# A change to a kernel

A Trainium2 kernel in raw Bass. Each change is traced through the code before it is run; then its result is given, and at the end why.

## The inputs

From the reference program:

~~~python
kernel_name = 'mk_decoder_postln_d2_seqx_r4_a55b09'
~~~

The reference program's inputs, by name, type and shape:

~~~text
x: float32 [4, 1024, 256]
ctx_1024: float32 [4, 77, 256]
L0_attn_rel_pos: float32 [1]
L0_attn_Wq: float32 [256, 256]
L0_attn_Wk: float32 [256, 256]
L0_attn_Wv: float32 [256, 256]
L0_attn_Wo: float32 [256, 256]
L0_xattn_W_out: float32 [256, 256]
L0_xattn_b_out: float32 [256]
L0_ffn_router_w: float32 [256, 64]
L0_ffn_router_b: float32 [64]
L0_ffn_w1: float32 [64, 256, 64]
L0_ffn_b1: float32 [64, 64]
L0_ffn_w2: float32 [64, 64, 256]
L0_ffn_b2: float32 [64, 256]
L0_ffn_sw1: float32 [2, 256, 512]
L0_ffn_sb1: float32 [2, 512]
L0_ffn_sw2: float32 [2, 512, 256]
L0_ffn_sb2: float32 [2, 256]
L1_attn_w_q: float32 [64, 256]
L1_attn_w_k: float32 [64, 256]
L1_attn_w_v: float32 [64, 256]
L1_attn_w_o: float32 [256, 64]
L1_attn_gate: float32 [1]
L1_attn_memory: float32 [64, 64]
L1_attn_memory_norm: float32 [64]
L1_xattn_W_q: float32 [256, 256]
L1_xattn_W_k: float32 [256, 256]
L1_xattn_W_v: float32 [256, 256]
L1_xattn_W_o: float32 [256, 256]
L1_xattn_b_o: float32 [256]
L1_ffn_router_w: float32 [8, 256]
L1_ffn_w_gate: float32 [8, 512, 256]
L1_ffn_w_up: float32 [8, 512, 256]
L1_ffn_w_down: float32 [8, 256, 512]
~~~

## The kernel

This version passes the check below. Parts that the changes do not touch are left out, as marked.

~~~python
from contextlib import ExitStack
import numpy as np
import concourse.bass as bass
from concourse import mybir
F32 = mybir.dt.float32
ALU = mybir.AluOpType
ACT = mybir.ActivationFunctionType
AX = mybir.AxisListType
P = 128
NB, SEQ, DM = 4, 1024, 256
NT = NB * SEQ
KC = DM // P
# ... lines 13 to 16 left out
RH, RD = 8, 32
MEM = 64
STEPS = SEQ // P
# ... lines 20 to 23 left out
K0 = 8
R0 = P
QUADS0 = -(-(NT * K0 // R0 + E0 - 1) // 4)
ROWS0 = 4 * QUADS0 * R0
CLEAR = 16
UNITS = ES * HS // P
# ... lines 30 to 35 left out
class Banks:
    def __init__(self, jobs, rings, uses):
        self.place, turn = {}, {r: 0 for r in rings}
        for job, ring in jobs:
            k = rings[ring][turn[ring] % len(rings[ring])]
            turn[ring] += 1
            self.place[job] = (k, uses.get(k, 0))
            uses[k] = uses.get(k, 0) + 1
def take(nc, sems, name):
    sems.append(nc.alloc_semaphore(name))
# ... lines 46 to 56 left out
class SharedExperts:
    def __init__(self, nc, ctx, sems):
        def sb(name, shape):
            return ctx.enter_context(nc.sbuf_tensor(f"shared_{name}", shape, F32))
        self.wide = ctx.enter_context(nc.psum_tensor("wide", [P, 4, 512], F32))
# ... lines 62 to 67 left out
    def load_rows(self, sp, src_t, s):
        for b in range(NB):
            at = b * SEQ + s * P
            sp.dma_start(self.sx[:, s % 2, :, b * P:(b + 1) * P],
                         src_t[:, at:at + P].rearrange("(c p) n -> p c n", p=P)).then_inc(self.sx_in[s % 2], 16)
# ... lines 73 to 103 left out
        self.eng, self.link = eng, link
    def __call__(self, ins):
        self.link.n += 1
        ins.then_inc(self.link.sem, 1)
        self.eng.wait_ge(self.link.sem, self.link.n)
class Rest:
    def __init__(self, nc, ctx, link):
        self.nc, self.link, self.begun = nc, link, False
        self.ones = ctx.enter_context(nc.sbuf_tensor("rest_ones", [P, 2, NB], F32))
    def __call__(self, pool):
        step = Step(pool, self.link)
        if not self.begun:
            self.begun = True
# ... lines 117 to 123 stand in the diff
        for stage, ahead, part in sequence:
# ... lines 125 to 137 stand in the diff
        out.append(job)
        for _ in range(behind.get(job, 0)):
            out.append(("unit", unit, 0))
            unit += 1
    assert unit == UNITS
    return out
def with_late(order):
    behind = [("x0t", 0, 1), ("sig", 0, 0), ("tri", 0, 1), ("num", 0, 1), ("ct", 0, 0), ("wo", 0, 1)]
    for i in range(4):
        behind += [("q", i, 1), ("mx", i, 1), ("mx", i, 3), ("num", i + 1, 1)]
    out = []
    for job in order:
        out.append(job)
        if job in behind:
            out.append(("late", STEPS * K0 + 1 - len(behind) + behind.index(job), 0))
    return out
# ... lines 154 to 169 stand in the diff
    ("ln2", 3, 0), ("put", 4, 0), ("lqk", 1, 0), ("mx", 2, 0), ("lv", 1, 0), ("sig", 1, 0), ("x2t", 3, 0),
    ("mx", 2, 1), ("x2t", 3, 1), ("kvt", 1, 0), ("rt", 3, 0), ("mx", 2, 2), ("tri", 1, 0), ("tri", 1, 1),
    ("mx", 2, 3), ("num", 1, 0), ("num", 1, 1), ("top", 3, 0), ("mt", 2, 0), ("up", 1, 0),
    ("sc", 2, 0), ("ct", 1, 0), ("x0t", 0, 0), ("x0t", 0, 1),
    ("sc", 2, 1), ("wo", 1, 0), ("wo", 1, 1), ("pv", 2, 0),
    ("sc", 2, 2), ("ln1", 1, 0), ("pv", 2, 1), ("sc", 2, 3), ("pv", 2, 2), ("pv", 2, 3),
]
def attention_phase(nc, sems, shared, layer, d, src, src_t, dst, dst_t, experts, prefetch, lists, slots, weights, page_ends,
# ... lines 178 to 184 stand in the diff
    E = experts
    R, K = (R0, K0) if first else (R1, K1)
    TS = NB * P
    with ExitStack() as ctx:
        def sb(name, shape, dt=F32):
            return ctx.enter_context(nc.sbuf_tensor(f"{name}_{layer}", shape, dt))
        def sem(name):
            return take(nc, sems, f"{name}_{layer}")
        wide = units.wide
        psum = {k: ctx.enter_context(nc.psum_tensor(f"bank{k}_{layer}", [P, 512], F32)) for k in range(4)}
        psum["w"] = wide
        ident = sb("ident", [P, P])
        head_mask = sb("head_mask", [P, P // XD])
# ... lines 198 to 204 left out
        wout = sb("wout", [P, KC, DM])
# ... lines 206 to 213 left out
        x1t = sb("x1t", [P, KC, TS])
        z2 = [sb("z2", [P, NB, DM])]
# ... lines 216 to 227 left out
        x2t = sb("x2t", [P, KC, TS])
# ... lines 229 to 233 left out
        before = sb("before", [P, P])
# ... lines 235 to 240 left out
        late = sb("late", [P, NB, E])
        chosen = sb("chosen", [P, NB, E])
        counts = sb("counts", [P, NB + 1, E])
        place = sb("place", [P, NB, E])
        slot = sb("slot", [P, NB, K])
        if first:
# ... lines 247 to 249 left out
            wo = sb("wo", [P, KC, DM])
# ... lines 251 to 255 left out
            b2 = sb("b2", [E, DM])
            sb2 = sb("sb2", [P, 2, DM])
            qk = units.sw1[:].rearrange("p c (a n) -> p (c a) n", a=2)
            v, kr = (units.sx[:, k].rearrange("p c (b n) -> p (c b) n", b=2) for k in range(2))
            prob = spare[:, 0:4096].rearrange("p (h n) -> p h n", h=2)
            z2 = [spare[:, n:n + 1024].rearrange("p (b n) -> p b n", b=NB) for n in (7168, 6144)] + z2
            zero = sb("zero", [P, DM])
# ... lines 263 to 266 left out
            x2s = sb("x2s", [P, NB, DM])
            rest = sb("rest", [P, NB, E])
            cw = sb("cw", [P, NB, E])
            cwt = sb("cwt", [E, TS])
            qt = x1t
        else:
            xt, qt = (units.sw2[:].rearrange("p (k c n) m -> p k c (n m)", k=2, c=KC)[:, k] for k in range(2))
            wlin = sb("wlin", [P, KC, 3, MEM])
            wo = sb("wo", [P, DM])
# ... lines 276 to 285 left out
            sig = sb("sig", [P, 2, 2, P])
# ... lines 287 to 295 left out
            x2 = units.sw1[:].rearrange("p k (b n) -> p k b n", b=NB)
# ... lines 297 to 300 left out
        full, free = shared.full, shared.free
# ... lines 302 to 305 left out
        xt_in = [sem(f"xt_in{k}") for k in range(2)] if first else None
# ... lines 307 to 309 left out
        x1b_done = sem("x1b_done")
        x2_done = sem("x2_done")
# ... lines 312 to 314 left out
        sent_rows = [sem(f"sent_rows{k}") for k in range(1 if first else 2)]
        mask_done = sem("mask_done")
        slot_done = sem("slot_done")
        scattered = [sem(f"scattered{k}") for k in range(3 if first else 2)]
        if first:
            cw_done = sem("cw_done")
            sent_cols = sem("sent_cols")
            sent_place, sent_cw = sem("sent_place"), sem("sent_cw")
            blank = [sem(f"blank{i}") for i in range(STEPS)]
# ... lines 324 to 327 left out
        def filled(eng, job):
            k, use = plan.place[job]
            eng.wait_ge(full[k], use + 1)
            return psum[k]
        def emptied(eng, job):
            k, use = plan.place[job]
            eng.wait_ge(free[k], use + 1)
        def empties(ins, job):
            ins.then_inc(free[plan.place[job][0]], 1)
        def col(t):
            return t.rearrange("(c p) n -> p c n", p=P)
        def blanks(i):
            most = [(NB * P * K0 * (n + 1) // R0 + E - 1) // CLEAR + 1 for n in range(STEPS)]
            return range(most[i - 1] if i else 0, most[i])
        def clearing(n):
            if n < 3:
                return [(0, at) for at in blanks(0)[n * 2:(n + 1) * 2]]
            return [(n - 2, at) for at in blanks(n - 2)] if n - 2 < STEPS else []
        loads = [(ident[:], d["ident"]), (head_mask[:], d["head_mask"]), (causal[:], d["causal"]),
                 (wout[:], col(d["wout"])), (bout[:], d["bout"]), (router[:], col(d["router"])),
                 (before[:], d["before"]), (ones_sq[:], d["ones_sq"]),
                 (ctx_t, d["ctx_t"].rearrange("b (c p) n -> p b c n", p=P))]
        if first:
            loads += [(wqk[:, :, 0:DM], col(d["wq"])), (wqk[:, :, DM:], col(d["wk"])), (wv[:], col(d["wv"])),
                      (wo[:], col(d["wo"])), (scale_qk[:, 0:2], d["decay_q"]), (decay_s[:], d["decay_s"]),
                      (block_mask[:], d["block_mask"]),
                      (router_b[:], d["router_b"].broadcast_to([P, E])), (b2[:], d["b2"]),
                      (sb2[:], d["sb2"]),
                      (ctx_rows, d["ctx"].rearrange("b k n -> k b n"))]
        else:
# ... lines 358 to 360 left out
            for h in range(2):
                rows_h = slice(h * MEM, (h + 1) * MEM)
                loads += [(wo[rows_h], d["wo1"]), (memory[rows_h, 0:MEM], d["memory"]),
# ... lines 364 to 370 left out
        def _(sp):
            def load(i):
                span = slice(i * P, (i + 1) * P)
                if kept:
                    of_rows, count = kept[i]
                    sp.wait_ge(of_rows, count)
                sp.dma_start(x[:, i % 2], src[:, span, :].rearrange("b s n -> s b n")).then_inc(x_in[i % 2], 16)
            def load_t(i):
                span = slice(i * P, (i + 1) * P)
                if first:
                    for b in range(NB):
                        sp.dma_start(xt[:, i % 2, :, b * P:(b + 1) * P],
                                     src_t[b, :, span].rearrange("(c p) n -> p c n", p=P)).then_inc(xt_in[i % 2], 16)
            begin_here(sp)
            load(0)
            load_t(0)
            for dst_ap, src_ap in loads:
                sp.dma_start(dst_ap, src_ap).then_inc(consts, 16)
            load(1)
            load_t(1)
            prefetch(sp, 0)
# ... lines 392 to 452 stand in the diff
                sp.wait_ge(sent_cols, 64 * STEPS)
                sp.wait_ge(sent_place, 16 * STEPS)
                sp.wait_ge(sent_cw, 16 * STEPS)
        @block.gpsimd
        def _(pool):
            step = Step(pool, shared.pool_step)
            def norm_scale(which, i):
                var, mean = mv[:, which, :, 1], mv[:, which, :, 0]
                pool.wait_ge(mv_done[which], 2 * (i + 1))
                step(nc.gpsimd.tensor_tensor(rs[:, which, 0], var, eps[:], ALU.add))
                nc.gpsimd.tensor_tensor(rs[:, which, 2], mean, minus[:], ALU.mult)
                step(nc.gpsimd.tensor_tensor(rs[:, which, 1], rs[:, which, 0], half[:], ALU.pow))
# ... lines 465 to 471 left out
            if first:
                nc.gpsimd.memset(zero[:], 0.0).then_inc(pool_ready, 1)
            pool.wait_ge(pool_ready, POOL_READY - (2 if first else 0))
            if not first:
                for n in range(LATE, LATE + 3):
                    late_on_pool(pool, n)
            pool.wait_ge(consts, 16 * len(loads))
            if first:
                for n in range(ES):
                    nc.gpsimd.tensor_tensor(b2[:], b2[:], sb2[0:E, n], ALU.add).then_inc(pool_ready, 1)
                    pool.wait_ge(pool_ready, POOL_READY - 1 + n)
            for stage, i, part_no in order:
                if stage == "late":
# ... lines 485 to 490 stand in the diff
                    nc.gpsimd.tensor_tensor(x1b[:, i % ahead], x[:, i % 2], bout[:].unsqueeze(1).broadcast_to([P, NB, DM]), ALU.add)\
                        .then_inc(x1b_done, 1)
# ... lines 493 to 510 stand in the diff
                        if b == 2:
                            pool.wait_ge(scattered[i % 2], 16 * (NB * K1 * (i // 2) + b * K1))
                        for k in range(K1):
                            pool.indirect_dma_start(
                                out=lists, out_offset=bass.IndirectOffsetOnAxis(ap=slots[:, b, i, k:k + 1], axis=0),
                                in_=x2[:, i % 2, b, :], in_offset=None).then_inc(scattered[i % 2], 16)
            if first:
                pool.wait_ge(blank[STEPS - 1], 16 * len(blanks(STEPS - 1)))
        @block.scalar
        def _(act):
            def move(out, in_, job):
                empties(nc.scalar.activation(out, in_, ACT.Copy), job)
# ... lines 523 to 526 left out
            for job in order:
                stage, i, p = job
                pair = slice(2 * p, 2 * p + 2)
                if stage == "unit":
                    units.activate(nc, act, i, wide[:, 0])
                if stage in ("v", "kt"):
                    ps = filled(act, job)
                    move((v if stage == "v" else kr)[:, pair], ps[:].rearrange("p (b n) -> p b n", b=2), job)
                if stage == "mix":
                    ps = filled(act, job)
                    move(ot[:, :, p * 2 * P:(p + 1) * 2 * P], ps[:].rearrange("p (c n) -> p c n", c=KC), job)
                if stage in ("x0t", "x1t", "x2t"):
                    out = {"x0t": xt, "x1t": x1t, "x2t": x2t}[stage]
                    ps = filled(act, job)
                    if stage == "x2t" and first and i:
                        act.wait_ge(sent_cols, 64 * i)
                    move(out[:, :, p * 2 * P:(p + 1) * 2 * P].rearrange("p c (b n) -> p b c n", b=2),
                         ps[:].rearrange("p (b c n) -> p b c n", b=2, c=KC), job)
                if stage == "lqk":
                    if i:
                        act.wait_ge(sig_done, i)
                    ps = filled(act, job)
                    nc.scalar.activation(grow[:, 0], ps[:], ACT.Exp)
                    empties(nc.scalar.activation(grow[:, 1], ps[:], ACT.Relu), job)
                if stage == "lv":
                    move(vt[:], filled(act, job)[:, 0:2 * P], job)
                if stage == "kvt":
                    ps = filled(act, job)
                    nc.scalar.activation(sigk[:], ps[:, 0:NB * MEM].rearrange("p (b n) -> p b n", b=NB), ACT.Copy)
                    move(v[:, :, 0:MEM], ps[:, NB * MEM:].rearrange("p (b n) -> p b n", b=NB), job)
                if stage == "ct":
                    move(combt[:], filled(act, job)[:, 0:2 * P], job)
                if stage == "q":
                    move(qt[:, p], filled(act, job)[:], job)
                if stage == "mt":
                    move(peak_t[:], filled(act, job)[:], job)
                if stage == "sc":
                    ps = filled(act, job)
                    empties(nc.scalar.activation(pt[0:CTX, p % 2].rearrange("k (j n) -> k j n", j=4), ps[0:CTX],
                                                 ACT.Exp, scale=score_scale), job)
                if stage == "rt":
                    act.wait_ge(lg_done, i + 1)
                    nc.scalar.activation(ex[:], lg[:], ACT.Exp).then_inc(ex_done, 1)
                if stage == "cwt":
                    ps = filled(act, job)
                    move(cwt[:], ps[0:E], job)
                if stage == "ln1":
# ... lines 574 to 577 left out
                if stage == "ln2":
                    act.wait_ge(rstd[1], i + 1)
                    if not first and i >= 2:
                        act.wait_ge(scattered[i % 2], 16 * NB * K1 * (i // 2))
                        act.wait_ge(sent_rows[i % 2], 16 * (i // 2))
                    for b in range(NB):
                        nc.scalar.activation(z2[i % 3][:, b] if first else x2[:, i % 2, b], z2[i % len(z2)][:, b], ACT.Identity,
                                             bias=rs[:, 1, 3, b:b + 1], scale=rs[:, 1, 1, b:b + 1])\
                            .then_inc(x2_done, 1)
        @block.vector
        def _(dve):
            step = Step(dve, shared.dve_step)
# ... lines 590 to 594 left out
            def norm_sums(which, job, z, residual):
                stage, i, p = job
                if first or stage == "wout":
                    of = slice(2 * p, 2 * p + 2)
                    numbers = (2 * p, 2 * p + 1)
                else:
                    of = slice(p, NB, 2)
                    numbers = (p, p + 2)
                ps = filled(dve, job)
# ... lines 604 to 667 left out
            for job in order:
# ... lines 669 to 730 left out
                if stage == "wout":
                    dve.wait_ge(x1b_done, i + 1)
                    ago = 3 if first else 1
                    if i >= ago:
                        dve.wait_ge(x2_done, NB * (i + 1 - ago))
                        if first:
                            emptied(dve, ("b2", i - ago, 1))
                            filled(dve, ("x2t", i - ago, 1))
                            dve.wait_ge(scattered[i % 3], 16 * NB * K0 * (i // 3))
# ... lines 740 to 774 left out
                if stage == "top" and first:
# ... lines 776 to 780 left out
                    if i:
                        dve.wait_ge(sent_cw, 16 * i)
                    nc.vector.tensor_tensor(cw[:], rest[:], tsum[:, 1].unsqueeze(2).broadcast_to([P, NB, E]),
                                            ALU.mult).then_inc(cw_done, 1)
# ... lines 785 to 789 left out
                if stage == "top" and not first:
# ... lines 791 to 797 left out
                    nc.vector.tensor_tensor(weights[:, :, i, :], top8[:, :, 0:K1],
                                            tsum[:, 1].unsqueeze(2).broadcast_to([P, NB, K1]), ALU.mult)
# ... lines 800 to 805 left out
                if stage == "rank":
                    ps = filled(dve, job)
# ... lines 808 to 822 left out
                    if first and i:
                        dve.wait_ge(sent_place, 16 * i)
                    nc.vector.tensor_tensor(place[:], ranks, base[:].unsqueeze(1).broadcast_to([P, NB, E]), ALU.add)
                    empties(nc.vector.tensor_tensor(late[:], ranks, book[:, 3].unsqueeze(1)
                                                    .broadcast_to([P, NB, E]), ALU.is_ge), job)
# ... lines 828 to 831 left out
                    step(nc.vector.tensor_tensor(late[:], late[:], book[:, 2].unsqueeze(1)
                                                 .broadcast_to([P, NB, E]), ALU.mult))
                    step(nc.vector.tensor_tensor(place[:], place[:], late[:], ALU.add))
                    if first:
                        step(nc.vector.tensor_tensor(place[:], place[:], chosen[:], ALU.mult))
                        for b in range(NB):
                            ins = nc.vector.max(slot[:, b], place[:, b])
                        step(ins)
                    else:
                        step(nc.vector.tensor_tensor(placed[:], hot[:],
                                                     place[:].unsqueeze(2).broadcast_to([P, NB, K1, E]), ALU.mult))
                        step(nc.vector.tensor_reduce(slot[:], placed[:], AX.X, ALU.add))
                    nc.vector.tensor_copy(slots[:, :, i, :], slot[:]).then_inc(slot_done, 1)
# ... lines 845 to 847 left out
                if stage == "b2":
                    ps = filled(dve, job)
                    if i:
                        dve.wait_ge(sent_rows[0], 16 * i)
                    pair = slice(2 * p, 2 * p + 2)
                    empties(nc.vector.tensor_tensor(x2s[:, pair], ps[:].rearrange("p (b n) -> p b n", b=2),
                                                    z2[i % 3][:, pair], ALU.add), job)
        @block.tensor
        def _(pe):
            mm, tr = nc.tensor.matmul, nc.tensor.transpose
            def take_bank(job):
                k, use = plan.place[job]
# ... lines 860 to 862 left out
            def fills(ins, job):
                ins.then_inc(full[plan.place[job][0]], 1)
            def quarter(r):
                return slice(32 * r, 32 * (r + 1))
            def toks(b):
                return slice(b * P, (b + 1) * P)
# ... lines 869 to 883 left out
            for job in order:
                stage, i, p = job
                if stage == "unit":
                    if i == 0:
                        emptied(pe, ("sc", STEPS - 1, NB - 1))
                    units.inward(nc, pe, i, wide[:, 0])
                    if i:
                        units.outward(nc, pe, i - 1, [wide[:, 1], wide[:, 2]])
                if stage in MARKS:
                    continue
                if stage in ("tri", "num") or (stage == "wo" and not first):
                    if p:
                        continue
                    outs = [take_bank((stage, i, h)) for h in range(2)]
                else:
                    out = take_bank(job)
                if stage == "qk":
                    pe.wait_ge(xt_in[i % 2], 64 * (i // 2 + 1))
                    for c in range(KC):
# ... lines 903 to 908 stand in the diff
                                     start=c == 0, stop=c == KC - 1)
                    fills(ins, job)
                if stage == "kt":
                    for a in range(2, 4):
                        emptied(pe, ("qk", i, a))
                    for bb in range(2):
                        for c in range(KC):
                            ins = tr(out[:, (bb * KC + c) * P:(bb * KC + c + 1) * P], qk[:, 2 + c, toks(2 * p + bb)],
                                     ident[:])
                    fills(ins, job)
                if stage == "ret":
                    for a in range(4):
                        emptied(pe, ("qk", i, a))
                    for bb in range(2):
                        for g in range(2):
                            for r in range(4):
                                at = (bb * 2 + g) * P
                                ins = mm(out[:, r, at:at + P], qk[quarter(r), 2 + g, toks(2 * p + bb)],
                                         qk[quarter(r), g, toks(2 * p + bb)], start=True, stop=True)
                    fills(ins, job)
                if stage == "mix":
                    emptied(pe, ("v", i, p))
                    emptied(pe, ("ret", i, p))
                    pe.wait_ge(state_done, i + 1)
                    for bb in range(2):
                        b = 2 * p + bb
                        for g in range(2):
                            at = g * 2 * P + bb * P
                            for r in range(4):
                                mm(out[quarter(r), at:at + P], state[:, b, g, r], qk[:, g, toks(b)], start=True,
                                   stop=False, skip_group_check=True)
                            for r in range(4):
                                h = 4 * g + r
                                of = (r * 4 + bb * 2 + g) * P
                                ins = mm(out[quarter(r), at:at + P], v[:, b, h * RD:(h + 1) * RD],
                                         prob[:, p, of:of + P], start=False, stop=True, skip_group_check=True)
                    fills(ins, job)
                if stage == "up" and first:
                    for h in range(2):
                        emptied(pe, ("kt", i, h))
                        emptied(pe, ("v", i, h))
                    for b in range(NB):
                        for g in range(2):
                            for r in range(4):
                                h = 4 * g + r
                                at = (b * 2 + g) * RD
                                ins = mm(out[quarter(r), at:at + RD], kr[:, b, h * RD:(h + 1) * RD],
                                         v[:, b, h * RD:(h + 1) * RD], start=True, stop=True)
                    fills(ins, job)
                if stage == "wo" and first:
                    emptied(pe, ("mix", i, p))
                    for bb in range(2):
                        for c in range(KC):
                            ins = mm(out[:, bb * DM:(bb + 1) * DM], ot[:, c, toks(2 * p + bb)], wo[:, c],
                                     start=c == 0, stop=c == KC - 1)
                    fills(ins, job)
                if stage in ("x0t", "x1t", "x2t"):
                    if stage == "x0t":
                        pe.wait_ge(x_in[i % 2], 16 * (i // 2 + 1))
                    else:
                        pe.wait_ge(x1_done if stage == "x1t" else x2_done, NB * i + 2 * p + 2)
                    for bb in range(2):
                        b = 2 * p + bb
                        of = x[:, i % 2, b] if stage != "x2t" else z2[i % 3][:, b] if first else x2[:, i % 2, b]
# ... lines 973 to 987 left out
                if stage == "kvt":
                    pe.wait_ge(sig_done, i + 1)
                    emptied(pe, ("lv", i, 0))
                    for n, of in enumerate((sig[:, 1, 0], sig[:, 1, 1], vt[:, 0:P], vt[:, P:])):
                        ins = tr(out[:, n * P:(n + 1) * P], of, ident[:])
                    fills(ins, job)
                if stage == "tri":
                    pe.wait_ge(sig_done, i + 1)
                    for b in range(2):
                        for h in range(2):
                            lanes = slice(h * MEM, (h + 1) * MEM)
                            ins = mm(outs[h][:, b * P:(b + 1) * P], sig[lanes, 1, b], sig[lanes, 0, b], start=True,
# ... lines 1000 to 1002 left out
                if stage == "num":
                    if i:
                        emptied(pe, ("up", i - 1, 0))
# ... lines 1006 to 1073 left out
                if stage == "pv":
                    emptied(pe, ("sc", i, p))
                    for what in range(2):
                        for c in range(KC):
                            at = (what * KC + c) * P
# ... lines 1079 to 1109 left out
                if stage == "cwt":
                    pe.wait_ge(cw_done, i + 1)
# ... lines 1112 to 1132 left out
def feed_order():
    begun = -(-PAGES_OF_STEP[0] // 4)
    order, unit, eighth, weigh, to_send = [], [UNITS], [0], [0], []
# ... lines 1136 to 1178 left out
def feed_phase(nc, sems, shared_sems, d, w1, w_in, lists, page_ends, results, slots, weights, last_x2, last_slots, src, src_t, dst,
# ... lines 1180 to 1183 left out
    order = feed_order()
    with ExitStack() as ctx:
# ... lines 1186 to 1219 left out
        put = sem("put")
# ... lines 1221 to 1264 left out
        def gather(pool, c):
# ... lines 1266 to 1275 left out
            if c:
                shared_sems.rest(pool)
            if c >= NG:
                pool.wait_ge(summed, c - NG + 1)
            for b in range(NB):
                pool.indirect_dma_start(
                    out=picked[:, c % NG, b, :], out_offset=None,
                    in_=results[0:-(-PAGES_OF_STEP[s] // 4) * 4 * R0, :],
                    in_offset=bass.IndirectOffsetOnAxis(ap=slots[:, b, s, k:k + 1], axis=0)).then_inc(got[c % NG], 16)
# ... lines 1285 to 1332 left out
        def _(sp):
            def load_quad(j):
                if j >= NX:
                    sp.wait_ge(x_full, j - NX + 1)
                sp.dma_start(x[:, j % NX], rows_of(lists, j)).then_inc(x_in[j % NX], 16)
# ... lines 1338 to 1354 left out
            def load_route(s):
                sp.dma_start(routed[:], route[s].rearrange("a p n -> p a n")).then_inc(routed_in, 16)
            load_route(0)
            shared = 2
            for kind, n in order:
                if kind == "quad":
                    if n == 0:
                        for of_before, count in put_before:
                            sp.wait_ge(of_before, count)
                        sp.wait_ge(put, 16 * NB * K0)
# ... lines 1365 to 1389 left out
        def _(pool):
            of_last, count = placed
            pool.wait_ge(of_last, count)
            for b in range(NB):
                for k in range(K0):
                    if k % 4 == 0:
                        shared_sems.rest(pool)
                    pool.indirect_dma_start(
                        out=lists, out_offset=bass.IndirectOffsetOnAxis(ap=last_slots[:, b, k:k + 1], axis=0),
                        in_=last_x2[:, b, :], in_offset=None).then_inc(put, 16)
# ... lines 1400 to 1438 left out
        def _(dve):
# ... lines 1440 to 1444 left out
            def stage(j):
# ... lines 1446 to 1449 left out
                for g, e in enumerate(chosen):
                    nc.vector.tensor_copy(w1s[:, j % NW1, g // 2, g % 2], w1[:, :, bass.ds(e * H0, H0)]).then_inc(staged, 1)
# ... lines 1452 to 1481 left out
            for kind, n in order:
# ... lines 1483 to 1487 left out
                if kind == "weigh":
                    s, part = n // 6, n % 3
                    pair = slice(n % 6 // 3 * 2, n % 6 // 3 * 2 + 2)
                    place, cw = (routed[:, a].rearrange("p (b e) -> p b e", b=NB)[:, pair] for a in range(2))
                    if n:
                        dve.wait_ge(weighed, n)
                    else:
                        dve.wait_ge(put, 16 * NB * K0)
# ... lines 1496 to 1581 left out
def gated_order():
    at = {}
    def put(T, item):
# ... lines 1585 to 1600 left out
    order = []
# ... lines 1602 to 1604 left out
def gated_phase(nc, sems, shared, d, wg, wu, w_in, lists, page_ends, results, slots, weights, src, dst, block, over,
# ... lines 1606 to 1608 left out
    NX, NY, NG, NA, NW = 3, 3, 4, 3, 3
    UNITS1 = STEPS * NB
    order = gated_order()
    with ExitStack() as ctx:
# ... lines 1613 to 1618 left out
        gp, up = [wide[:, k] for k in range(2)], [wide[:, 2 + k] for k in range(2)]
# ... lines 1620 to 1662 left out
        def _(sp):
            def load(T):
                if T >= NX:
                    sp.wait_ge(x_full, T - NX + 1)
                sp.dma_start(x[:, T % NX], page(lists, T)).then_inc(x_in[T % NX], 16)
# ... lines 1668 to 1684 left out
            for kind, n in order:
# ... lines 1686 to 1692 left out
                if kind == "out":
# ... lines 1694 to 1697 left out
                    at = b * SEQ + s * P
                    sp.dma_start(dst[at:at + P, :], acc[:, s % NA, b]).then_inc(stored[s % NA], 16)
# ... lines 1700 to 1704 left out
        def _(pool):
            begin_here(pool)
            nc.gpsimd.memset(half[:], -0.5)
            nc.gpsimd.memset(eps[:], LN_EPS).then_inc(shared.ready, 1)
            pool.wait_ge(shared.ready, 2)
            def gather(u):
# ... lines 1711 to 1716 left out
                for k in range(K1):
                    pool.indirect_dma_start(
                        out=picked[:, u % NG, k, :], out_offset=None, in_=results[0:PAGES1_OF_STEP[s] * R1, :],
                        in_offset=bass.IndirectOffsetOnAxis(ap=slots[:, b, s, k:k + 1], axis=0)).then_inc(got[u % NG], 16)
# ... lines 1721 to 1748 left out
        def _(dve):
# ... lines 1750 to 1763 left out
            dve.wait_ge(shared.turned, 2)
            work(nc.vector.tensor_copy(expert_i[:], hp[0:1, 0:P]))
            assert step[0] == PLANNED, step
            def stage(T):
# ... lines 1768 to 1770 left out
                for n, w in enumerate((wg, wu)):
                    nc.vector.tensor_copy(ws[:, T % NW, n], w[:, :, bass.ds(e * H1, H1)]).then_inc(staged, 1)
# ... lines 1773 to 1779 left out
            for kind, n in order:
                if kind == "tile":
# ... lines 1782 to 1787 left out
                    nc.vector.tensor_tensor(h[:, n % 2], gate[:, n % 2], up[n % 2][:], ALU.mult).then_inc(h_done, 1)
# ... lines 1789 to 1814 left out
        def _(pe):
# ... lines 1816 to 1851 left out
            tr(hp[0:1, 0:P], of_page[:], ident[:]).then_inc(shared.turned, 1)
# ... lines 1853 to 1861 left out
def decoder(nc, a, out):
# ... lines 1863 to 1871 left out
    layer0.update(wq=a["L0_wq"], wk=a["L0_wk"], wv=a["L0_wv"], wo=a["L0_wo"], wout=a["L0_wout"], bout=a["L0_bout"],
                  router=a["L0_router"], router_b=a["L0_router_b"], b2=a["L0_b2"], sb2=a["L0_sb2"],
                  sw1=a["L0_sw1"], sw2=a["L0_sw2"], sb1=a["L0_sb1"])
    layer1 = {k: a[k] for k in ("ident", "head_mask", "ctx_t", "causal", "iota", "before", "ones_sq")}
    layer1.update(wq1=a["L1_mq"], wk1=a["L1_mk"], wv1=a["L1_mv"], wo1=a["L1_mo"], gate=a["L1_gate"],
                  memory=a["L1_memory"], mem_norm=a["L1_norm"], mem_norm_rows=a["L1_norm_rows"],
                  wq=a["L1_wq"], wk=a["L1_wk"], wv=a["L1_wv"], wout=a["L1_wout"], bout=a["L1_bout"],
                  router=a["L1_router"])
    with ExitStack() as ctx:
# ... lines 1881 to 1897 left out
        shared = Shared(nc, sems)
        shared.rest = Rest(nc, ctx, shared.pool_step)
        experts = SharedExperts(nc, ctx, sems)
        with nc.Block() as block:
            over, put_before, placed = attention_phase(
                nc, sems, shared, 0, layer0, a["x"], a["x_t"], res1, res1_t, E0, load_layer0, lists0, slots0, weights0, page_ends0,
                halves[1], route0, block, units=experts)
            last_x2 = halves[1][:, 6144:7168].rearrange("p (b n) -> p b n", b=NB)
            over, kept, late_on_pool, late_on_vector = feed_phase(
                nc, sems, shared, dict(w2=a["L0_w2"], b1=a["L0_b1"], ident=a["ident"], tile_no=a["dest"]), as_cols[0], w_in, lists0, page_ends0, results0,
                       slots0, weights0, last_x2, slots0[:, :, STEPS - 1], res1, res1_t, mid, halves[1], route0,
                       block, over, put_before, placed, sums_memory, experts)
            over, put_before = attention_phase(
                nc, sems, shared, 1, layer1, mid.rearrange("(b s) n -> b s n", b=NB), None, res2, None, E1, load_layer1,
                        lists0, slots1, weights1, page_ends1, block=block, over=over, kept=kept,
                            late_on_pool=late_on_pool, late_on_vector=late_on_vector, units=experts)
            gated_phase(nc, sems, shared, dict(wd=a["L1_wd"], ident=a["ident"], tile_no=a["dest"]), as_cols[0], as_cols[1], w_in,
                        lists0, page_ends1, results0, slots1, weights1, res2, out,
                        block, over, put_before, experts.wide)
def shape_constants():
    gamma = 1.0 - 2.0 ** (-5.0 - np.arange(RH))
    at = np.arange(P)
# ... lines 1920 to 1975 left out
~~~

## The check

Each version is built for the chip and then run in the instruction-level simulator with its race detector on. The run must end, and the outputs must be finite and agree with the reference within bounds. A version can fail by a data race, a semaphore race, a deadlock, NaN or inf, wrong values, a read of memory that it has not written, or a refusal by the build. The simulator fills memory that was never written with NaN and refuses most reads of bytes that still belong to an earlier tile. The race detector takes semaphore waits and drains, with what follows from them, as order. Queue order serves between TensorE's matmuls and transposes, except in the row-tile case below; on another engine it does not order a compute instruction's write after an earlier compute instruction's read, whatever the distance. It also counts as data races, when nothing orders them, two engines on one PSUM bank and 32-partition quadrant, reads included; two matmuls from different row tiles of one tiling mode into one bank and quadrant; and two Pool instructions in which different Q7 cores both read or both write the same 16 partitions, the cores being counted from each operand's start partition. A wait on an engine's compute instruction covers its earlier compute instructions. Most reads of SBUF or PSUM bytes last written under another tensor's name are refused, padding included.

## Change 1, to the kernel above

~~~diff
--- before.py
+++ after.py
@@ -117,7 +117,7 @@
             step(self.nc.gpsimd.memset(self.ones[:], 1.0))
         step(self.nc.gpsimd.tensor_tensor(self.ones[:, 1], self.ones[:, 0], self.ones[:, 0], ALU.pow))
 WIDE = ("ret", "mx", "sc")
-MARKS = ("ln1", "ln2", "top", "put", "sig", "late", "unit")
+MARKS = ("ln1", "ln2", "res", "top", "put", "sig", "late", "unit")
 def steady(sequence):
     order = []
     for n in range(STEPS + max(ahead for _, ahead, _ in sequence)):
@@ -125,13 +125,8 @@
             if 0 <= n - ahead < STEPS:
                 order.append((stage, n - ahead, part))
     return order
-def drained(order):
-    job = ("rank", STEPS - 2, 0)
-    order = [j for j in order if j != job]
-    order.insert(order.index(("wout", STEPS - 1, 1)) + 1, job)
-    return order
 def with_units(order):
-    behind = {("rank", STEPS - 2, 0): 2, ("x2t", STEPS - 1, 1): 1, ("rt", STEPS - 1, 0): 2, ("cwt", STEPS - 1, 0): 1,
+    behind = {("wout", STEPS - 1, 1): 2, ("x2t", STEPS - 1, 1): 1, ("rt", STEPS - 1, 0): 2, ("rank", STEPS - 1, 0): 1,
               ("b2", STEPS - 1, 1): 2}
     out, unit = [], 0
     for job in order:
@@ -154,16 +149,13 @@
 def bank_jobs(order):
     return [(job, "wide" if job[0] in WIDE else "narrow") for job in order if job[0] not in MARKS]
 SEQUENCE0 = [
-    ("x1t", 1, 0), ("x1t", 1, 1), ("ln2", 2, 0), ("put", 4, 1), ("qk", 0, 0),
-    ("mx", 1, 0), ("qk", 0, 1), ("mx", 1, 1), ("qk", 0, 2), ("mx", 1, 2), ("qk", 0, 3), ("mx", 1, 3),
-    ("v", 0, 0), ("x2t", 2, 0), ("x2t", 2, 1),
-    ("ret", 0, 0), ("rank", 3, 0), ("put", 3, 0), ("mt", 1, 0), ("v", 0, 1), ("kt", 0, 0),
-    ("sc", 1, 0), ("rt", 2, 0), ("kt", 0, 1),
-    ("ret", 0, 1), ("mix", 0, 0), ("pv", 1, 0), ("top", 2, 0),
-    ("sc", 1, 1), ("mix", 0, 1), ("wo", 0, 0),
-    ("sc", 1, 2), ("pv", 1, 1), ("up", 0, 0),
-    ("sc", 1, 3), ("wo", 0, 1), ("cwt", 2, 0), ("pv", 1, 2), ("wout", 1, 0), ("b2", 2, 0), ("b2", 2, 1),
-    ("pv", 1, 3), ("wout", 1, 1), ("ln1", 0, 0),
+    ("wo", 1, 0), ("wo", 1, 1), ("put", 3, 0), ("v", 0, 0), ("v", 0, 1), ("ln1", 1, 0),
+    ("wout", 2, 0), ("wout", 2, 1), ("cwt", 3, 0), ("put", 3, 1), ("qk", 0, 0), ("x1t", 1, 0), ("x1t", 1, 1),
+    ("mx", 1, 0), ("ln2", 2, 0), ("qk", 0, 1), ("b2", 3, 0), ("b2", 3, 1), ("mx", 1, 1), ("res", 1, 0), ("put", 3, 2),
+    ("qk", 0, 2), ("x2t", 2, 0), ("x2t", 2, 1), ("mx", 1, 2), ("put", 3, 3), ("qk", 0, 3), ("mx", 1, 3), ("put", 3, 4),
+    ("kt", 0, 0), ("ret", 0, 0), ("kt", 0, 1), ("put", 3, 5), ("mt", 1, 0), ("rt", 2, 0), ("put", 3, 6), ("put", 3, 7),
+    ("sc", 1, 0), ("mix", 0, 0), ("top", 2, 0), ("ret", 0, 1), ("pv", 1, 0), ("sc", 1, 1), ("mix", 0, 1), ("up", 0, 0),
+    ("rank", 2, 0), ("sc", 1, 2), ("pv", 1, 1), ("sc", 1, 3), ("pv", 1, 2), ("pv", 1, 3),
 ]
 SEQUENCE1 = [
     ("x1t", 2, 0), ("x1t", 2, 1), ("wout", 3, 0), ("wout", 3, 1), ("q", 2, 0), ("rank", 4, 0), ("q", 2, 1),
@@ -178,7 +170,7 @@
                     spare=None, route=None, block=None,
                     over=(), kept=(), late_on_pool=None, late_on_vector=None, units=None):
     first = layer == 0
-    order = with_units(drained(steady(SEQUENCE0))) if first else with_late(steady(SEQUENCE1))
+    order = with_units(steady(SEQUENCE0)) if first else with_late(steady(SEQUENCE1))
     prep_jobs = [] if first else [(("key", b, 0), "narrow") for b in range(NB)]
     plan = Banks(prep_jobs + bank_jobs(order), {"wide": ["w"], "narrow": [0, 1, 2, 3]}, shared.uses)
     score_scale = 1.0 if first else float(XD) ** -0.5
@@ -392,61 +384,62 @@
             if first:
                 sp.wait_ge(pool_ready, 3)
             out_rows = dst.rearrange("(b s) n -> s b n", b=NB)
-            for n in range(STEPS + 3):
-                i = n - 2 if first else n - 3
-                if first:
-                    for k, at in clearing(n):
-                        sp.dma_start(lists[at * CLEAR * R0:(at + 1) * CLEAR * R0, :].rearrange("(p t) n -> p t n", p=P),
-                                     zero[:].unsqueeze(1).broadcast_to([P, CLEAR * R0 // P, DM])).then_inc(blank[k], 16)
-                if first and n == 1:
+            for n in range(STEPS + 3 if first else 0):
+                for k, at in clearing(n):
+                    sp.dma_start(lists[at * CLEAR * R0:(at + 1) * CLEAR * R0, :].rearrange("(p t) n -> p t n", p=P),
+                                 zero[:].unsqueeze(1).broadcast_to([P, CLEAR * R0 // P, DM])).then_inc(blank[k], 16)
+                if n == 1:
                     sp.dma_start(units.sb1[:], d["sb1"]).then_inc(units.sb1_in, 16)
-                if first and n == STEPS:
-                    filled(sp, ("v", STEPS - 1, 1))
+                if 0 <= n - 3 < STEPS:
+                    emptied(sp, ("b2", n - 3, 0))
+                    emptied(sp, ("b2", n - 3, 1))
+                    sp.dma_start(out_rows[(n - 3) * P:(n - 2) * P], x2s[:]).then_inc(sent_rows[0], 16)
+                if 0 < n and n + 1 < STEPS:
+                    filled(sp, ("x1t", n - 1, 0))
+                    filled(sp, ("x1t", n - 1, 1))
+                    sp.wait_ge(x1b_done, n)
+                    load(n + 1)
+                if 0 <= n - 2 < STEPS:
+                    emptied(sp, ("x2t", n - 2, 0))
+                    emptied(sp, ("x2t", n - 2, 1))
+                    for b in range(NB):
+                        at = b * SEQ + (n - 2) * P
+                        sp.dma_start(dst_t[:, at:at + P].rearrange("(c p) n -> p c n", p=P),
+                                     x2t[:, :, b * P:(b + 1) * P]).then_inc(sent_cols, 16)
+                if n + 2 < STEPS:
+                    filled(sp, ("v", n, 1))
+                    filled(sp, ("qk", n, 3))
+                    load_t(n + 2)
+                if n == STEPS - 1:
+                    filled(sp, ("v", n, 1))
+                    filled(sp, ("qk", n, 3))
                     sp.dma_start(units.sw2[:], d["sw2"].rearrange("e (c p) n -> p (e c) n", p=P)).then_inc(units.sw2_in, 16)
-                    filled(sp, ("up", STEPS - 1, 0))
+                    filled(sp, ("up", n, 0))
                     for e in range(ES):
                         sp.dma_start(units.sw1[:, :, e * HS:(e + 1) * HS],
                                      d["sw1"][e].rearrange("(c p) n -> p c n", p=P)).then_inc(units.sw1_in, 16)
                     sp.wait_ge(sent_cols, 64 * 2)
                     for k in range(2):
                         units.load_rows(sp, dst_t, k)
-                if not first and n == 7:
+                if 0 <= n - 2 < STEPS:
+                    sp.wait_ge(cw_done, n - 1)
+                    sp.dma_start(route[n - 2, 1], cw[:].rearrange("p b e -> p (b e)")).then_inc(sent_cw, 16)
+                    sp.wait_ge(slot_done, n - 1)
+                    sp.dma_start(route[n - 2, 0], place[:].rearrange("p b e -> p (b e)")).then_inc(sent_place, 16)
+            for n in range(0 if first else STEPS + 3):
+                i = n - 3
+                if n == 7:
                     for of_rows, count in kept[-3:]:
                         sp.wait_ge(of_rows, count)
                     prefetch(sp, 1)
-                if not first and 2 <= n < STEPS:
+                if 2 <= n < STEPS:
                     filled(sp, ("x1t", n - 2, 0))
                     filled(sp, ("x1t", n - 2, 1))
                     sp.wait_ge(x1b_done, n - 1)
                     load(n)
-                if first and 1 <= i <= STEPS:
-                    sp.wait_ge(slot_done, i)
-                    sp.dma_start(route[i - 1, 0], place[:].rearrange("p b e -> p (b e)")).then_inc(sent_place, 16)
                 if 0 <= i < STEPS:
-                    span = slice(i * P, (i + 1) * P)
-                    if first:
-                        emptied(sp, ("x2t", i, 0))
-                        emptied(sp, ("x2t", i, 1))
-                        for b in range(NB):
-                            at = b * SEQ + i * P
-                            sp.dma_start(dst_t[:, at:at + P].rearrange("(c p) n -> p c n", p=P),
-                                         x2t[:, :, b * P:(b + 1) * P]).then_inc(sent_cols, 16)
-                        sp.wait_ge(cw_done, i + 1)
-                        sp.dma_start(route[i, 1], cw[:].rearrange("p b e -> p (b e)")).then_inc(sent_cw, 16)
-                        emptied(sp, ("b2", i, 0))
-                        emptied(sp, ("b2", i, 1))
-                        sp.dma_start(out_rows[span], x2s[:]).then_inc(sent_rows[0], 16)
-                    else:
-                        sp.wait_ge(x2_done, NB * (i + 1))
-                        sp.dma_start(out_rows[span], x2[:, i % 2]).then_inc(sent_rows[i % 2], 16)
-                if n + 2 < STEPS and first:
-                    filled(sp, ("v", n, 1))
-                    load_t(n + 2)
-                if first and 0 < n and n + 1 < STEPS:
-                    filled(sp, ("x1t", n - 1, 0))
-                    filled(sp, ("x1t", n - 1, 1))
-                    sp.wait_ge(x1b_done, n)
-                    load(n + 1)
+                    sp.wait_ge(x2_done, NB * (i + 1))
+                    sp.dma_start(out_rows[i * P:(i + 1) * P], x2[:, i % 2]).then_inc(sent_rows[i % 2], 16)
             for k, done in enumerate(sent_rows):
                 sp.wait_ge(done, 16 * len(range(k, STEPS, len(sent_rows))))
             if first:
@@ -485,6 +478,7 @@
                     late_on_pool(pool, i)
                 if stage == "ln1":
                     norm_scale(0, i)
+                if stage == ("res" if first else "ln1"):
                     pool.wait_ge(x1_done, NB * (i + 1))
                     if i >= ahead:
                         emptied(pool, ("wout", i - ahead, 1))
@@ -493,18 +487,18 @@
                 if stage == "ln2":
                     norm_scale(1, i)
                 if stage == "put" and first and i < STEPS - 1:
-                    pool.wait_ge(slot_done, i + 1)
-                    pool.wait_ge(blank[i], 16 * len(blanks(i)))
-                    for b in range(NB):
-                        if b and i == STEPS - 2:
-                            shared.rest(pool)
-                        elif b:
-                            landed = K0 * NB * (i // 3) + (5 * b if part_no == 0 else 5 * NB + (K0 - 5) * b)
-                            pool.wait_ge(scattered[i % 3], 16 * landed)
-                        for k in range(0, 5) if part_no == 0 else range(5, K0):
-                            pool.indirect_dma_start(
-                                out=lists, out_offset=bass.IndirectOffsetOnAxis(ap=slots[:, b, i, k:k + 1], axis=0),
-                                in_=z2[i % 3][:, b, :], in_offset=None).then_inc(scattered[i % 3], 16)
+                    if part_no == 0:
+                        pool.wait_ge(slot_done, i + 1)
+                        pool.wait_ge(blank[i], 16 * len(blanks(i)))
+                    elif i == STEPS - 2:
+                        shared.rest(pool)
+                    else:
+                        pool.wait_ge(scattered[i % 3], 16 * (K0 * NB * (i // 3) + 4 * part_no))
+                    b, at = part_no // 2, 4 * (part_no % 2)
+                    for k in range(at, at + 4):
+                        pool.indirect_dma_start(
+                            out=lists, out_offset=bass.IndirectOffsetOnAxis(ap=slots[:, b, i, k:k + 1], axis=0),
+                            in_=z2[i % 3][:, b, :], in_offset=None).then_inc(scattered[i % 3], 16)
                 if stage == "put" and not first:
                     pool.wait_ge(slot_done, i + 1)
                     for b in range(NB):
@@ -903,6 +897,7 @@
                         ins = mm(out[:], wqk[:, c, p * P:(p + 1) * P], xt[:, i % 2, c], start=c == 0, stop=c == KC - 1)
                     fills(ins, job)
                 if stage == "v":
+                    pe.wait_ge(xt_in[i % 2], 64 * (i // 2 + 1))
                     for bb in range(2):
                         for c in range(KC):
                             ins = mm(out[:, bb * DM:(bb + 1) * DM], xt[:, i % 2, c, toks(2 * p + bb)], wv[:, c],
~~~

### Trace

1. Hunks in order.
 a. `MARKS` gains `"res"`; such jobs take no bank.
 b. `drained` is deleted; `with_units` moves its anchors to `wout 7`, `x2t 7`, `rt 7`, `rank 7`, `b2 7`.
 c. `SEQUENCE0` is rewritten: `wo`, `ln1`, `res` at lag 1, `wout`, `rank` at lag 2, `cwt`, `b2`, `put` at lag 3, `put` in eight parts.
 d. `attention_phase` uses `with_units(steady(SEQUENCE0))`.
 e. The SP loop splits by layer and is reordered: `blank`, `sent_rows`, `sent_cols`, `sent_cw`, `sent_place`, `x_in`, `xt_in`, `sw1`, `sw2`, `sx`.
 f. Pool: the `x1b` add moves to `res` in layer 0.
 g. Pool: `put` part p issues four scatters, with waits on `scattered[i % 3]` or `rest`.
 h. PE: `v` waits on `xt_in`.

2. Unit anchors. New counts are 2+1+2+1+2 = 8, the old were 2+1+2+1+2 = 8, so `assert unit == UNITS` keeps its total. Tick n holds job i = n − lag. `wout 7` falls in tick 9; `sc 7` is lag 1, tick 8; `ret 7` tick 7. Unit 0 waits `emptied(pe, ("sc", 7, 3))`, earlier in every list, and no `mx`, `ret` or `sc` follows. The units therefore meet `wide` free.

3. Do the engines' lists wait on later items? All share one order. Tick n: `wo n-1` needs `mix n-1` of tick n−1. `wout n-2` needs `x1b_done` n−1, given by `res n-2` in tick n−1. `res i` waits for `x1_done` of `ln1 i`, earlier in its tick, and for `wout i-ahead`. The value of `ahead` is left out, but even 1 means `wout i-1`, which is in tick i+1 before `res i`. `cwt i` in tick i+3 needs `top i` of tick i+2. `put i` in tick i+3 needs `rank i` of tick i+2. All point backwards.

4. `xt`. `v` now precedes `qk`, so the added `pe.wait_ge(xt_in[i % 2], 64 * (i // 2 + 1))` supplies the first-read wait: 64 for i=0, 1, 256 for i=6, 7. Reload of slot n%2 follows `filled(sp, ("v", n, 1))` and `filled(sp, ("qk", n, 3))`, the last reads. The `sw2` load at n=7 waits on the same two jobs for step 7; step 6's were awaited at n=6. Layer 1's two views of `sw2` hold the same 2048 floats that a two-slot `xt` holds, which agrees with an alias protected here.

5. `sw1` and `sx` hold `qk`, `v`, `kr`. Is a load early now that n=7 rather than 8 issues it? It waits `filled(sp, ("up", n, 0))` with n=7. In the tick `up` follows `kt`, both `ret` and both `mix`, all the PE readers; queue order serves on PE. Their writers were awaited through `emptied` of `qk`, `kt`, `v`. `sent_cols` ≥ 128 covers steps 0 and 1, because ACT holds step 2's evacuation until 128. That closes it.

6. SP order, trip n. First clearing n−2, used by `put n-2` in tick n+1. Then `b2 n-3`, `x1t n-1` with `x1b_done` n, `x2t n-2`, `v n`/`qk n`, `top n-2`, `rank n-2`: all tick n. Middle trip n=6: `x2s` of step 3, x load 7, `x2t` of 4, `cw` and `place` of 4. In tick 7, `b2 4` waits `sent_rows` 64, `x2t 5` waits `sent_cols` 320, `top 5` waits `sent_cw` 80, `rank 5` waits `sent_place` 80; trip 6 sent each of them. So the stop at `up 7` in trip 7 cannot hold its own producers. Last trips: n=9 sends `x2t`, `cw`, `place` of 7; n=10 sends `x2s` of 7. The closing totals are met.

7. `x` and `x1b`. Trip n reloads slot (n+1)%2 after `x1t n-1` and `x1b_done` n, that is after `res n-1`. Step n+1 is needed at `wo n+1`, tick n+2. Does moving the wait out of `ln1` let Pool overwrite `rs[:, 0]` while ACT reads it? `ln1 i+1` in tick i+2 follows `res i` in tick i+1, which waits `x1_done` 4(i+1), so ACT has finished.

8. `mv` and `rs[:, 1]`. `wo i+1` writes `mv[:, 0]` after DVE consumed `mx i`; PE reached `mx i` after `x1t i`, which waits `x1_done`. For the second norm, `wout i+1` follows DVE's `rt i`, behind `x2t i`, behind `x2_done`. Both are ordered transitively.

9. Scatter counts. Eight parts of 4 give 32 per step = NB·K0, the figure in `16 * NB * K0 * (i // 3)`. Step 4, slot 1: parts 1..7 wait 16·(32+4)…16·(32+28); each is the exact sum issued so far, so a partial DMA cannot meet it. Batches and columns: part 5 gives b=2, k 4..7; part 7 gives b=3. Step 6 uses `rest` for pacing, and its completion is left to the total after the phase, as the per-step sum remains 32. `rest` works only on its own `ones` through `pool_step`. `wout 7` waits 16·32·2 on slot 1, steps 1 and 4, issued by tick 7. Step 7's `put` is skipped and done by the next phase.

10. `z2` reuse. `wout i` overwrites `z2[i%3]` in tick i+2; `b2 i-3` and the scatters of i−3 sit in tick i, with waits on both plus `filled` of `x2t`. No loss.

11. `cw`. Can `top i+1` overwrite `cw` under PE's `cwt i`, now in a later tick? DVE does `b2 i` in tick i+3 before `top i+1`; `filled` of `b2 i` comes after the `cwt i` transpose on PE, and the Trainium skill's TensorE page says matmuls start and complete in program order. `sent_cw` 16(i+1) guards the DMA. `cwt` is likewise rewritten only after PE has passed `b2`.

12. Other single buffers. `ot`: `wo i` is first in tick i+1, `mix i+1` later, so its `filled` orders ACT's rewrite. `pt`: order sc0, pv0, sc1, sc2, pv1, sc3, pv2, pv3 puts pv0 before sc2 and pv1 before sc3. `place`, `chosen`: `rank i` ends tick i+2 and `top i+1` is in the next. `prob[:, 0]`: `ret(i+1, 0)` follows `mix(i, 0)`.

13. Layer 1. `ln1` still runs both parts, SP keeps i = n−3 with the same waits. The values returned as `over` and `put_before` are left out; the totals they could name are unchanged.

14. Weighing: no fault was met. The riskiest new access is the `sx`/`sw1` load in trip 7, closed by `filled(sp, ("up", n, 0))`; next the `cw` rewrite, closed by `b2`'s `filled`. The remaining doubt lies in unprinted waits that may have leaned on the old order. The forecast is that it passes.

Verdict before the run: it passes the check (chance of passing: 80 in 100).

### Result

The version passed the check. It also gave the right result on a Trainium2 chip.

## Why change 1 passed

A near version failed with a data race:

~~~text
RaceCondition: Single-core race (core 0)
READ(shared_sw2) without proper synchronization with prior op WRITE(shared_sw2) that updates xt_in1_0 to 16, but this READ only waited on xt_in1_0 >= 0. The prior op is SDMA packets on HWDGE queue of SP (qSPDynamicHW) engines 0,1,2,3,4,5,6,7,8,9,10,11,12,13,14,15 (#26 on engine 0).
Prior Instruction I-78 :  SP DMACopy out=[dt.float32@shared_sw2_set+1024:[[2048, 128], [512, 2], [1, 128]]] in=[dt.float32@in_x_t_set+128:[[1024, 128], [131072, 2], [1, 128]]] queue=qSPDynamicHW mode=Copy oob_is_err=True cce_op=AluOpType.bypass single_packet=False ant_dge_precooked=True  update:S[xt_in1_0]+=16
[cut]
~~~

From that version to this one:

~~~diff
--- before.py
+++ after.py
@@ -898,4 +898,5 @@
                     fills(ins, job)
                 if stage == "v":
+                    pe.wait_ge(xt_in[i % 2], 64 * (i // 2 + 1))
                     for bb in range(2):
                         for c in range(KC):
~~~

The easiest place to break was the first read of `xt` in each step. `SEQUENCE0` now runs `("v", 0, 0)` and `("v", 0, 1)` ahead of `("qk", 0, 0)`. In the passing kernel all four `qk` jobs came before `v`, so the wait under `if stage == "qk"` covered `v` through PE's own order.

The added `pe.wait_ge(xt_in[i % 2], 64 * (i // 2 + 1))` restores that cover. `load_t` issues four DMAs of 16 per step, so 64 means that the whole slot has landed. The Trainium skill's DMA page gives the rule: only the full increment shows that all data landed.

The near version lacks only this line. Its message names a write to `shared_sw2_set+1024` from `in_x_t_set+128`: slot 1, step 1, b = 0, the first DMA of `load_t(1)`. The read had waited only for `xt_in1_0 >= 0`. The reading instruction is cut; it is likely the first `v` matmul of step 1, the first job to touch slot 1. The later `qk` wait comes too late.

The reload of a slot is held by `filled(sp, ("v", n, 1))` and `filled(sp, ("qk", n, 3))`. The `sw1` and `sx` loads in trip 7 are held by `filled(sp, ("up", n, 0))`.

The trace in hindsight. The forecast was right. Step 4 decided it: it saw that `v` now precedes `qk` and that the added wait supplies the first read, with 64 for steps 0 and 1 and 256 for 6 and 7. The near run bears this out. Its clause "step 6's were awaited at n=6" is false: `if n + 2 < STEPS` last holds at n = 5, so trip 6 waits on neither `v 6` nor `qk 6`. The conclusion stands, since step 7's jobs follow them on PE and the two waits at n = 7 cover them.

Step 12 is false in "`rank i` ends tick i+2": `sc`, `pv`, `sc`, `pv`, `pv` follow it in `SEQUENCE0`, five jobs. Its conclusion stands, since `top i+1` is in the next tick.

Step 8 rested on left-out DVE lines for the readers of `mx` and `rt`; step 3 did not need the unprinted `ahead`, since its argument holds for any value from 1 up. The pass settles the doubt in step 14 about unprinted waits, for this order.

To carry over. When a job list is reordered, find for each loaded buffer the job that now reads it first on its engine, and check that a wait in this job or earlier on its engine covers the load's full semaphore count, directly or through another engine's signal; a wait in a sibling job protects only what comes after it.
